# A change to a kernel

A Trainium2 kernel in raw Bass for eight cores. Each change is traced through the code before it is run; then its result is given, and at the end why.

## The inputs

The reference program's inputs, by name, type and shape, before any split over the cores:

~~~text
x: float32 [16, 128, 256]
ctx_2048: float32 [16, 128, 256]
L0_ffn_gate_w: float32 [8, 256]
L0_ffn_gate_b: float32 [8]
L0_ffn_w1: float32 [8, 512, 256]
L0_ffn_b1: float32 [8, 512]
L0_ffn_w2: float32 [8, 256, 256]
L0_ffn_b2: float32 [8, 256]
L1_xattn_Wh: float32 [2, 128, 128]
L1_xattn_wg_w: float32 [256, 256]
L1_xattn_wo_w: float32 [256, 256]
L1_xattn_gn_gamma: float32 [256]
L1_xattn_gn_beta: float32 [256]
L1_ffn_router_w: float32 [2048, 256]
L1_ffn_router_b: float32 [2048]
L1_ffn_expert_w: float32 [8, 256, 256]
L1_ffn_expert_b: float32 [8, 256]
L2_xattn_Wq: float32 [256, 256]
L2_xattn_bq: float32 [256]
L2_xattn_Wkv: float32 [256, 512]
L2_xattn_bkv: float32 [512]
L2_xattn_Wp: float32 [256, 256]
L2_xattn_bp: float32 [256]
L2_ffn_gate_w: float32 [1024, 256]
L2_ffn_gate_b: float32 [1024]
L2_ffn_val_w: float32 [1024, 256]
L2_ffn_val_b: float32 [1024]
L2_ffn_out_w: float32 [256, 1024]
L2_ffn_out_b: float32 [256]
L3_xattn_Wq: float32 [256, 2048]
L3_xattn_Wk: float32 [256, 512]
L3_xattn_Wv: float32 [256, 512]
L3_xattn_Wo: float32 [2048, 256]
L3_xattn_q_norm_w: float32 [128]
L3_xattn_k_norm_w: float32 [128]
L3_ffn_gate_w: float32 [8, 256]
L3_ffn_shared_gate_w: float32 [1, 256]
L3_ffn_shared_gate_up_w: float32 [1408, 256]
L3_ffn_shared_down_w: float32 [256, 704]
L3_ffn_w13: float32 [8, 352, 256]
L3_ffn_w2: float32 [8, 256, 176]
~~~

## The kernel

This version passes the check below. Parts that the changes do not touch are left out, as marked.

~~~python
from contextlib import ExitStack
from concourse import mybir
F32, BF16, F16, U32, F32R = mybir.dt.float32, mybir.dt.bfloat16, mybir.dt.float16, mybir.dt.uint32, mybir.dt.float32r
ALU = mybir.AluOpType
ACT = mybir.ActivationFunctionType
AX = mybir.AxisListType
CORES = 8
P = 128
BATCH, SEQ, D = 16, 128, 256
ROWS = SEQ // CORES
T = BATCH * ROWS // P
TOK = T * P
PER = P // ROWS
KB = D // P
CT = BATCH * SEQ
CTILES = CT // P
BANK = 512
EPS_LN = 1e-5
MAGIC = 1.5 * 2.0 ** 23
class Steps:
    def __init__(self, eng, sem):
        self.eng, self.sem, self.n = eng, sem, 0
# ... lines 23 to 31 left out
    at = [start]
# ... lines 33 to 46 left out
    take.at = at
    return take
def build(nc, d, out):
    ctx = ExitStack()
    with ctx:
# ... lines 52 to 60 left out
        ctxT_r = sb("ctxT_r", [P, KB, CT], F32R)
# ... lines 62 to 71 left out
        ps = ctx.enter_context(nc.psum_tensor("ps", [P, 8, BANK], F32))
        A_WORDS, B_WORDS, C_WORDS = 13056, 10304, 23700
        A = sb("arena_a", [P, A_WORDS])
# ... lines 75 to 77 left out
        with nc.sbuf_tensor("arena_c", [P, C_WORDS], F32) as C:
            pass
        C_r = sb("arena_c_r", [P, C_WORDS], F32R)
# ... lines 81 to 85 left out
        x_done = sem("x_done")
        ln_var, ln_rstd, ln_xn = sem("ln_var"), sem("ln_rstd"), sem("ln_xn")
        ln_tr, ln_ev = sem("ln_transposed"), sem("ln_copied")
        v_own, a_own, g_own = sem("v_own"), sem("a_own"), sem("g_own")
# ... lines 90 to 98 left out
        def x_final(eng, k):
            eng.wait_ge(*consts) if k == 0 else eng.wait_ge(x_done, k)
        def rsqrt_gpsimd(gs, to, mean_sq, scale, eps, at=0):
# ... lines 102 to 106 left out
        def statistics(vs, k):
# ... lines 108 to 113 left out
            for t in range(T):
                last = nc.vector.bn_aggr(out=bn_mv[:, t, :], in_=bn_st[:, t, :])
            last.then_inc(ln_var, 1)
        def ln_vector(vs, k):
            statistics(vs, k)
            vs.eng.wait_ge(ln_rstd, k + 1)
            for t in range(T):
                last = nc.vector.tensor_scalar(xn[:, t, :], x_res[:, t, :], bn_mv[:, t, 0:1], rstd[:, t:t + 1],
                                               ALU.subtract, ALU.mult)
            last.then_inc(ln_xn, 1)
        def ln_gpsimd(gs, k):
            gs.eng.wait_ge(ln_var, k + 1)
            rsqrt_gpsimd(gs, rstd[:, 0:T], bn_mv[:, 0:T, 1], 1.0, EPS_LN).then_inc(ln_rstd, 1)
# ... lines 127 to 135 left out
        def ln_scalar(act, k):
            act.wait_ge(ln_tr, ln_count(k))
            nc.scalar.activation(xnT[:].rearrange("p k t -> p (k t)"), ps[:, LN_BANK, :], ACT.Copy).then_inc(ln_ev, 1)
# ... lines 139 to 142 left out
        ctxT_in = load(0, sem("ctxT_in"), (ctxT[:, :, CT // 2:CT], d["ctxT"][:, :, CT // 2:CT]), order=0.5)
# ... lines 144 to 156 left out
        def l0_attention():
            PAIRS, PT = T * PER // 2, PER // 2
            PLACES = 3
# ... lines 160 to 168 left out
            q_made, sc_made, mx, ex, nm = sem("a0_q"), sem("a0_scores"), sem("a0_max"), sem("a0_exp"), sem("a0_normed")
            tr, cp_v, cp_a = sem("a0_prob_transposed"), sem("a0_copied_v"), sem("a0_copied_a")
            pv, masked = sem("a0_products"), sem("a0_values_masked")
            SC, TR, PV = 0, 4, 7
            TURN, PRODUCT = 2, 3
            FIRST_ROUND = PAIRS + TURN - 3
            def vector(vs):
# ... lines 176 to 181 left out
                for t in range(T):
                    for e in range(2):
                        last = nc.vector.tensor_scalar(q[:, t, e, :], x_res[:, t, :], bn_mv[:, t, 0:1], scale_eo[:, e, t:t + 1],
                                                       ALU.subtract, ALU.mult)
                    last.then_inc(q_made, 1)
                for i in range(PAIRS + PRODUCT):
# ... lines 188 to 193 left out
                    if 0 <= m < PAIRS:
                        eng.wait_ge(ex, m + 1)
                        vs.mark(nc.vector.reciprocal(rinv[:, m, :], sums[:, m, :]))
                        vs.wait()
                        for r in range(4):
                            to = prob[:, m % PLACES, r, :]
                            last = nc.vector.tensor_scalar(to, to, rinv[:, m, r:r + 1], None, ALU.mult)
                        last.then_inc(nm, 1)
# ... lines 202 to 208 left out
                eng.wait_ge(pv, PAIRS)
                nc.vector.tensor_tensor(x_res[:], x_res[:], ps[:, PV, :].rearrange("p (t c) -> p t c", t=T), ALU.add).then_inc(x_done, 1)
            def gpsimd(gs):
# ... lines 212 to 214 left out
                ln_gpsimd(gs, 0)
# ... lines 216 to 222 left out
            def scalar(ss):
                eng = ss.eng
                nc.scalar.activation(warm, ones[:, 0:1], ACT.Exp)
                for i in range(PAIRS + TURN):
                    if i < PAIRS:
                        eng.wait_ge(mx, i + 1)
                        after(eng, tr, i - PLACES + 1)
                        for r in range(4):
                            last = nc.scalar.activation(prob[:, i % PLACES, r, :],
                                                        ps[:, SC + 2 * (i % 2) + r // KB, r % KB * D:(r % KB + 1) * D], ACT.Exp,
                                                        bias=nmax[:, i, r:r + 1], accum_out=sums[:, i, r:r + 1])
                        last.then_inc(ex, 1)
                    n = i - TURN
                    if n >= 0:
                        eng.wait_ge(tr, n + 1)
                        after(eng, pv, n)
                        nc.scalar.activation(probT[:, 1, :, :].rearrange("p a b -> p (a b)"), ps[:, TR + 1, :], ACT.Copy).then_inc(cp_a, 1)
# ... lines 240 to 243 left out
            def tensor(ts):
# ... lines 245 to 250 left out
                def scores(i):
# ... lines 252 to 254 left out
                    after(eng, ex, i - 1)
# ... lines 256 to 270 left out
                def product(i):
# ... lines 272 to 280 left out
                    m.then_inc(pv, 1)
# ... lines 282 to 291 left out
        EXPERT_SEMS = {n: sem("experts_" + n) for n in ("logits", "diffs", "chosen", "split", "w_transposed", "w_copied", "ab",
                                                      "sigmoid", "w_rows", "y", "out")}
        def three(to, w, x, start, stop, **kw):
            (w_high_, w_low), (x_high_, x_low) = w, x
            for n, (a, b) in enumerate(((w_high_, x_high_), (w_high_, x_low), (w_low, x_high_))):
                m = nc.tensor.matmul(to, a, b, start=start and n == 0, stop=stop and n == 2, **kw)
            return m
# ... lines 299 to 301 left out
        def experts(name, k, weights, down, take_in, take, small_after, NB, E, act_scale, biased, done, blocks_done, between,
                    halves, parts_before, down_parts, split_early=None):
# ... lines 304 to 308 left out
            if biased:
# ... lines 310 to 318 left out
            place_f, diff = take([T, 2]), take([T, 9])
            ex, ex_sum, ex_rec, rw = take([T, 9]), take([T]), take([T]), take([T, 2])
# ... lines 321 to 324 left out
            AB, SLOTS, WE, OUT, MISC = 0, 3, 3, 4, LN_BANK
            logits, diffs, chosen, split, w_tr, w_cp, ab, sig, web, ym, om = EXPERT_SEMS.values()
            once = done + 1
            DEEP = 3
            x_h, x_l = halves([KB, TOK], F32R), halves([KB, TOK], F32R)
            w_h, w_l = split_early or (halves([DEEP, 2, KB, P], F32R), halves([DEEP, 2, KB, P], F32R))
# ... lines 331 to 337 left out
                if not down_parts:
                    return b + 1
                return b + 1 if b < 2 else max(4, 2 * b - 1)
            def w2_step(b):
                return min(2 * b + 4, NB + b + 1) if b > 0 else 3
            def is_rounded(eng, step):
# ... lines 344 to 351 stand in the diff
            def round_w2(eng, b):
                if b == 0:
                    eng.wait_ge(*w2_in)
                after(eng, om, block(b - DEEP + 1))
                nc.scalar.activation(w2_h[:, b % DEEP, :], w2[:, b, :], ACT.Copy).then_inc(rounded, 1)
            def rest_w(eng, b):
                is_rounded(eng, w_step(b))
                nc.gpsimd.tensor_tensor(w_l[:, b % DEEP], wab[:, :, :, b * P:(b + 1) * P], w_h[:, b % DEEP], ALU.subtract).then_inc(rests, 1)
            def rest_w2(eng, b):
                is_rounded(eng, w2_step(b))
                nc.gpsimd.tensor_tensor(w2_l[:, b % DEEP, :], w2[:, b, :], w2_h[:, b % DEEP, :], ALU.subtract).then_inc(rests, 1)
            def block(n):
                return blocks_done + n if n > 0 else 0
            def bias_parts(vs):
# ... lines 366 to 371 left out
                    vs.mark(nc.vector.tensor_tensor(b2_rest, b2, b2_parts[:, 0, :], ALU.subtract))
# ... lines 373 to 375 left out
                    vs.mark(nc.vector.tensor_tensor(b2_parts[:, 2, :], b2_rest, b2_parts[:, 1, :], ALU.subtract))
# ... lines 377 to 384 left out
            if split_early:
                FIRST_EXPERTS.update(vector=bias_parts, scalar=weights_rounded, gpsimd=weights_rests)
            def vector(vs):
# ... lines 388 to 390 left out
                nc.vector.tensor_tensor(x_l, xnT[:], x_h, ALU.subtract).then_inc(vector_parts, 1)
                eng.wait_ge(*small_in)
                eng.wait_ge(logits, once)
                got = ps[:, MISC, 0:T * E].rearrange("p (j e) -> p j e", j=T)
                if biased:
# ... lines 396 to 403 left out
                if biased:
                    nc.vector.tensor_tensor(diff[:, :, 0], top[:, :, 0], top[:, :, 1], ALU.subtract).then_inc(diffs, 1)
                else:
                    nc.vector.tensor_tensor(diff[:, :, 0:8], lg[:, :, 0:8], top[:, :, 0:1].broadcast_to([P, T, 8]), ALU.subtract)
                    nc.vector.tensor_tensor(diff[:, :, 8], top[:, :, 1], top[:, :, 0], ALU.subtract).then_inc(diffs, 1)
# ... lines 409 to 412 left out
                eng.wait_ge(chosen, once)
                if not biased:
                    vs.mark(nc.vector.tensor_reduce(ex_sum, ex[:, :, 0:8], axis=AX.X, op=ALU.add))
# ... lines 416 to 419 left out
                    vs.mark(nc.vector.tensor_tensor(rw[:, :, 1], ex[:, :, 8], ex_rec, ALU.mult))
                vs.wait()
                for w, n in ((w_one, 0), (w_two, 1)):
                    for j in range(T):
                        vs.mark(nc.vector.tensor_scalar(w[:, j, :], iota8[:], place_f[:, j, n:n + 1], rw[:, j, n:n + 1],
                                                        ALU.is_equal, ALU.mult))
# ... lines 426 to 431 stand in the diff
                vs.wait()
                vs.mark(nc.vector.tensor_copy(parts3[:, :, 1, :], rest))
                vs.wait()
                nc.vector.tensor_tensor(parts3[:, :, 2, :], rest, parts3[:, :, 1, :], ALU.subtract).then_inc(split, 1)
                for b in range(NB):
                    if between:
# ... lines 438 to 441 left out
                    if biased:
# ... lines 443 to 452 left out
                    if down_parts:
                        vs.mark(nc.vector.tensor_tensor(y[:, s, :], ps[:, WE, 0:TOK], v[:, s, :], ALU.mult))
                        vs.mark(nc.vector.tensor_tensor(y_h[:, s, :], ps[:, WE, 0:TOK], v[:, s, :], ALU.mult))
                        vs.wait()
                        nc.vector.tensor_tensor(y_l[:, s, :], y[:, s, :], y_h[:, s, :], ALU.subtract).then_inc(ym, 1)
                    else:
                        nc.vector.tensor_tensor(y[:, s, :], ps[:, WE, 0:TOK], v[:, s, :], ALU.mult).then_inc(ym, 1)
                eng.wait_ge(om, block(NB))
# ... lines 461 to 473 stand in the diff
                    if b + DEEP < NB:
                        rest_w(eng, b + DEEP)
                    if down_parts and b + 1 < NB:
                        rest_w2(eng, b + 1)
                    if between:
                        between.gpsimd(gs, b)
            def scalar(ss):
                eng = ss.eng
                if not split_early:
# ... lines 483 to 487 left out
                ln_scalar(eng, k)
                xnT_ready(eng, k)
                nc.scalar.activation(x_h, xnT[:], ACT.Copy).then_inc(rounded, 1)
                eng.wait_ge(diffs, once)
                if biased:
# ... lines 493 to 499 stand in the diff
                        eng.wait_ge(w_tr, once)
                        nc.scalar.activation(wT, ps[0:3 * E, MISC, BANK // 2:BANK // 2 + TOK // 2].bitcast(BF16), ACT.Copy).then_inc(w_cp, 1)
                    eng.wait_ge(ab, block(b + 1))
                    after(eng, ym, block(b - 1))
                    nc.scalar.activation(sg[:, b % 2, :], ps[:, AB + b % SLOTS, 0:TOK], ACT.Sigmoid, scale=act_scale,
                                         bias=ba_s[:, b:b + 1] if biased else 0.0).then_inc(sig, 1)
# ... lines 506 to 511 left out
            def tensor(ts):
# ... lines 513 to 524 left out
                def products(b):
                    after(eng, ym, block(b - SLOTS + 1))
                    eng.wait_ge(rests, rests_before + w_step(b))
                    eng.wait_ge(vector_parts, vector_before + (2 if biased else 1))
                    for n in range(2):
                        for kb in range(KB):
                            m = three(ps[:, AB + b % SLOTS, n * TOK:(n + 1) * TOK], [part[:, b % DEEP, n, kb, :] for part in (w_h, w_l)],
# ... lines 532 to 536 left out
                def down_(b):
# ... lines 538 to 540 left out
                    for j in range(T):
                        to = ps[:, OUT, j * D:(j + 1) * D]
                        if down_parts:
                            m = three(to, [part[:, b % 2, j * P:(j + 1) * P] for part in (y_h, y_l)], [part[:, b % DEEP, :] for part in (w2_h, w2_l)],
                                      b == 0 and j == 0, b == NB - 1, skip_group_check=True)
                            continue
                        m = nc.tensor.matmul(to, y[:, b % 2, j * P:(j + 1) * P], w2[:, b, :], start=b == 0 and j == 0,
                                             stop=b == NB - 1 and not biased, skip_group_check=True)
                        if b == NB - 1 and biased:
                            for n3 in range(3):
                                m = nc.tensor.matmul(to, wT[:, j * P:(j + 1) * P], b2_parts[:, n3, :], start=False, stop=n3 == 2,
# ... lines 552 to 555 left out
                eng.wait_ge(split, once)
# ... lines 557 to 561 left out
                eng.wait_ge(w_cp, once)
# ... lines 563 to 573 left out
        def l0_ffn():
            NB = 16
            W = carve(A, 0, A_WORDS)
# ... lines 577 to 580 left out
            parts = C_r[:, 0:8192].rearrange("p (l n k s w) -> p l s n k w", l=2, n=2, k=KB, s=8)[:, :, 5:8]
            return experts("m0", 1, (wab, first), (w2, second), take, take, 0, NB, 8, 1.702, True, 0, 0, KeysBetween,
                           carve(B_r, 2080, B_WORDS), (0, 0, 0), False, (parts[:, 0], parts[:, 1]))
        def l3_ffn():
            NB = 17
            SPLIT_WORDS = 6656
            W = carve(A, 0, A_WORDS)
# ... lines 588 to 592 left out
            return experts("m3", 7, (wab, first), (w2, second), take, carve(C, SPLIT_WORDS, C_WORDS), 6.5, NB, 9, 1.0, False, 1, 16, None,
                           carve(C_r, 0, SPLIT_WORDS), (17 + SPLIT3_PARTS, 16 + SPLIT3_PARTS, 3), True)
        def l1_attention():
# ... lines 596 to 599 left out
            ctx_nat = A[:, 2304:2304 + CTILES * D].rearrange("p (b c) -> p b c", b=BATCH)
# ... lines 601 to 631 left out
            def vector(vs):
# ... lines 633 to 664 left out
                for t in range(T):
                    last = nc.vector.bn_aggr(out=gn_mv[:, t, :], in_=gn_st[:, t, :])
                last.then_inc(var_made, 1)
# ... lines 668 to 677 left out
                for t in range(T):
                    eng.wait_ge(pr, t + 1)
                    last = nc.vector.tensor_tensor(x_res[:, t, :], x_res[:, t, :], ps[:, PR + t, 0:D], ALU.add)
                last.then_inc(x_done, 1)
# ... lines 682 to 689 left out
            def scalar(ss):
# ... lines 691 to 695 left out
                nc.scalar.activation(qT, both(Q), ACT.Copy).then_inc(copied, 1)
                keys_scalar(ss, 5, True)
                eng.wait_ge(made, Q2_MADE)
                nc.scalar.activation(q2T, both(Q2), ACT.Copy).then_inc(copied, 1)
# ... lines 700 to 702 left out
                nc.scalar.activation(sums_by_group, ps[:, ST, 0:H * P], ACT.Copy).then_inc(copied, 1)
# ... lines 704 to 709 left out
                nc.scalar.activation(mixed[:, 0, :, :].rearrange("p k c -> p (k c)"), ps[:, MIXED[0], :], ACT.Copy).then_inc(cc, 1)
# ... lines 711 to 802 left out
        def l1_ffn():
            E, O = 8, D
# ... lines 805 to 820 left out
            LG, EX, BI = 0, 0, 4
# ... lines 822 to 825 left out
            HALF = E // 2
            def vector(vs):
# ... lines 828 to 830 left out
                def two_largest(t):
# ... lines 832 to 856 left out
                    nc.vector.tensor_tensor(gap[:, t, :], m1[:, t, :], m2[:, t, :], ALU.subtract).then_inc(tm, 1)
                def mix(t):
                    eng.wait_ge(pm, t + 1)
                    for e in range(E):
# ... lines 861 to 864 left out
                        last = nc.vector.scalar_tensor_tensor(junk[:, 1, e, :], lg[:, t, e, :], 0.0, p1[:, t, :], op0=ALU.is_gt, op1=ALU.mult,
# ... lines 866 to 898 left out
                eng.sem_inc(x_done, 1)
            def gpsimd(gs):
# ... lines 901 to 903 left out
                for t in range(T):
                    eng.wait_ge(tm, 2 * t + 1)
                    for half in range(2):
                        l = lg[:, t, half * HALF:(half + 1) * HALF, :]
                        nc.gpsimd.tensor_tensor(l, l, m2[:, t, :].unsqueeze(1).broadcast_to([P, HALF, O]), ALU.subtract).then_inc(dm, 1)
            def scalar(ss):
# ... lines 910 to 918 left out
                for t in range(T):
                    eng.wait_ge(ct, t + 1)
                    after(eng, bm, t)
                    nc.scalar.activation(cT, ps[0:E, BI, 0:P], ACT.Copy).then_inc(cc, 1)
                    if t == 0:
                        for n in range(PAIRS):
                            eng.wait_ge(em, n + 1)
                            for e in range(2):
                                last = nc.scalar.activation(lg[:, 0, 2 * n + e, :], ps[:, EX + n, e * O:(e + 1) * O], ACT.Copy,
                                                            scale=c[:, 0, 2 * n + e:2 * n + e + 1])
                            last.then_inc(xa, 1)
# ... lines 930 to 1026 left out
        def keys_scalar(ss, u, first):
            eng = ss.eng
            if first:
# ... lines 1030 to 1033 left out
                nc.scalar.activation(staged(u, 0), a2_b_pairs(u), ACT.Copy).then_inc(kp0, 1)
            else:
                eng.wait_ge(kr1, u + 1)
                nc.scalar.activation(staged(u, 1), a2_b_pairs(u), ACT.Copy).then_inc(kp1, 1)
# ... lines 1038 to 1045 left out
        def keys_gpsimd(gs, u, first):
            eng = gs.eng
            if first:
                eng.wait_ge(kp0, u + 1)
                nc.gpsimd.tensor_tensor(a2_b_pairs(u), a2_b_pairs(u), staged(u, 0), ALU.subtract).then_inc(kr1, 1)
            else:
                eng.wait_ge(kp1, u + 1)
                nc.gpsimd.tensor_tensor(staged(u, 2), a2_b_pairs(u), staged(u, 1), ALU.subtract).then_inc(kp2, 1)
# ... lines 1054 to 1136 left out
        def values_vector(vs):
# ... lines 1138 to 1144 left out
            for kb in range(KB):
                vs.mark(nc.vector.tensor_scalar(a2_vT[:, kb, :], a2_vT[:, kb, :], a2_vrec[:, kb:kb + 1], MAGIC, ALU.mult, ALU.add))
                last = nc.vector.tensor_scalar(a2_wp[:, kb, :], a2_wp[:, kb, :], a2_vstep[:, kb:kb + 1], None, ALU.mult)
            last.then_inc(wp_ok, 1)
            vs.wait()
            nc.vector.tensor_scalar(a2_vq, a2_vT, MAGIC, None, ALU.subtract).then_inc(vq, 1)
        VFILL = 4
        def values_turn(n):
            nc.tensor.wait_ge(vq, 1)
            if n == 0:
                nc.tensor.wait_ge(kcp, CTILES)
                nc.tensor.wait_ge(kread, UNITS)
            after(nc.tensor, vt_cp, n - 1)
            for k in range(VFILL):
                for kb in range(KB):
                    c = n * VFILL + k
                    m = nc.tensor.transpose(banked(PROJ + n % 2, F16)[:, (k * KB + kb) * P:(k * KB + kb + 1) * P],
                                            a2_vq[:, kb, c * P:(c + 1) * P], ident_hf[:])
            m.then_inc(vt_tn, 1)
        def values_turned_scalar(ss, n):
            ss.eng.wait_ge(vt_tn, n + 1)
            nc.scalar.activation(a2_vi[:, n * VFILL:(n + 1) * VFILL, :].rearrange("p c e -> p (c e)"), banked(PROJ + n % 2, F16), ACT.Copy
                                 ).then_inc(vt_cp, 1)
        def l2_attention():
            LEVELS = 255.0
            N, HALVES, HALF, PLACES = H2 * T, 2, CT // 2, 3
            take = carve(C, SCR, C_WORDS)
            nT = take([2, CTILES, P], F16)
            ao, aT, o = take([T, D]), take([KB, TOK]), take([T, D])
            less = take([P], F16)
# ... lines 1175 to 1179 left out
            EXS = 3
            hi = carve(A, 6144, A_WORDS)
            ex = hi([EXS, CT])
            low = ex.rearrange("p a t -> p (a t)").bitcast(F16).rearrange("p (a t b) -> p a t b", a=EXS, b=2)[:, :, :, 0]
# ... lines 1184 to 1188 left out
            tt, pv, om = sem("a2_n_turned"), sem("a2_products"), sem("a2_out")
# ... lines 1190 to 1192 left out
            QU = UNITS
# ... lines 1194 to 1198 left out
            def rounded(gs, n):
# ... lines 1200 to 1204 left out
                for half, level in enumerate((first[:, j, h:h + 1], LEVELS)):
                    eng.wait_ge(em, HALVES * n + half + 1)
                    x = part(n, half, ex)
                    nc.gpsimd.tensor_scalar(x, x, level, MAGIC_LOW, ALU.mult, ALU.add).then_inc(nm[half], 1)
            def turned(n, half):
                c = CTILES // 2
                return nT[:, n % 2, half * c:(half + 1) * c, :].rearrange("p c q -> p (c q)").bitcast(F32)
            def copied_first(eng, n):
                eng.wait_ge(tt, HALVES * n + 1)
                after(eng, pv, n - 1)
                nc.vector.tensor_copy(turned(n, 0), ps[:, NT, :]).then_inc(ta[0], 1)
            def copied_second(eng, n):
                eng.wait_ge(tt, HALVES * n + 2)
                after(eng, pv, n - 1)
                nc.scalar.activation(turned(n, 1), ps[:, NT, :], ACT.Copy).then_inc(ta[1], 1)
# ... lines 1220 to 1223 left out
            def vector(vs):
# ... lines 1225 to 1234 left out
                nc.vector.tensor_scalar(a2_b[:, QU % 2, :, :], a2_a, MAGIC, MAGIC, ALU.add, ALU.subtract).then_inc(kint, 1)
                eng.wait_ge(zeroed, 3)
                for j in range(T):
                    eng.wait_ge(ktn, CTILES + j + 1)
                    to, src = q_rows(1, j)
                    nc.vector.tensor_copy(to, src).then_inc(qcp, 1)
                for i in range(N + 4):
                    if 0 <= i - 3 < N and (i - 3) % T == T - 1:
                        h = (i - 3) // T
                        eng.wait_ge(pv, i - 3 + 1)
                        nc.vector.tensor_copy(ao[:, :, h * E2:(h + 1) * E2], ps[:, PVB, 0:T * E2].rearrange("p (j e) -> p j e", e=E2)
                                              ).then_inc(om, 1)
                    if i < N:
# ... lines 1248 to 1253 left out
                    if 0 <= i - 1 < N:
                        copied_first(eng, i - 1)
                eng.wait_ge(nm[0], N)
# ... lines 1257 to 1268 left out
                nc.vector.tensor_tensor(x_res[:], x_res[:], o, ALU.add).then_inc(x_done, 1)
            def gpsimd(gs):
                eng = gs.eng
                eng.wait_ge(vq, 1)
                nc.gpsimd.memset(a2_qT.rearrange("p h t -> p (h t)"), 0.0).then_inc(zeroed, 1)
                ln_gpsimd(gs, 4)
# ... lines 1275 to 1280 stand in the diff
                eng.wait_ge(kint, QU + 1)
                after(eng, ktn, CTILES)
                for q in range(2):
                    last = nc.scalar.activation(a2_parts[QU % 2][:, :, q, :, :],
                                                a2_b_pairs(QU)[:, :, q, :].unsqueeze(2).broadcast_to([P, T * HPAIRS, 3, E2]), ACT.Copy)
                last.then_inc(qp, 1)
                eng.wait_ge(zeroed, 3)
                for j in range(T):
                    eng.wait_ge(ktn, CTILES + j + 1)
                    to, src = q_rows(0, j)
                    nc.scalar.activation(to, src, ACT.Copy).then_inc(kcp, 1)
                def exps(n, half):
# ... lines 1293 to 1296 left out
                    else:
                        nc.scalar.activation(less_first[:, j, h:h + 1], bias[:, n % 2, 0:1], ACT.Exp, scale=-1.0, bias=bias[:, n % 2, 1:2]
                                             ).then_inc(fm, 1)
                    nc.scalar.activation(part(n, half, ex), score(n, half), ACT.Exp, scale=sq[:, j, h:h + 1], bias=bias[:, n % 2, half:half + 1],
                                         accum_out=sums[:, j, h, half:half + 1]).then_inc(em, 1)
                for i in range(N + 1):
                    if i < N:
                        exps(i, 0)
# ... lines 1305 to 1313 stand in the diff
                    sizes_scalar(n, scratch)
            def tensor(ts):
                eng = ts.eng
                ln_tensor(eng, 4)
                xnT_ready(eng, 4)
                eng.wait_ge(vt_cp, CTILES // VFILL)
                project(QU, xnT, a2_wq)
                eng.wait_ge(qp, 1)
                for j in range(T):
                    after(eng, kcp, CTILES + j)
# ... lines 1324 to 1328 left out
                eng.wait_ge(kcp, CTILES + T)
# ... lines 1330 to 1338 left out
                def turn(n, half):
                    eng.wait_ge(nm[half], n + 1)
                    after(eng, ta[1 - half], n + half)
                    for c in range(CTILES // 2):
                        k = half * (CTILES // 2) + c
                        m = nc.tensor.transpose(banked(NT, F16)[:, c * P:(c + 1) * P], low[:, n % EXS, k * P:(k + 1) * P], ident_hf[:])
                    m.then_inc(tt, 1)
                def product(n):
# ... lines 1347 to 1352 left out
                    for c in range(CTILES):
                        v = a2_vi[:, c, h * E2:(h + 1) * E2]
                        nc.tensor.matmul(ps[:, PVB, c0:c0 + E2], nT[:, n % 2, c, :], v, start=c == 0, stop=False)
                        m = nc.tensor.matmul(ps[:, PVB, c0:c0 + E2], less, v, start=False, stop=c == CTILES - 1)
                    m.then_inc(pv, 1)
                for i in range(-1, N + 2):
                    if 0 <= i - 1 < N:
                        turn(i - 1, 0)
                    if i + 1 < N:
# ... lines 1362 to 1364 left out
                    if 0 <= i - 1 < N:
                        turn(i - 1, 1)
                    if i + 1 < N:
# ... lines 1368 to 1383 left out
        F2 = carve(A, 0, A_WORDS)
        f2_raw = F2([3, KB * HID])
        F2.at[0] = 11776
        F2_T = [F2([KB * HID], BF16), A[:, 0:HID].bitcast(BF16), A[:, HID:2 * HID].bitcast(BF16)]
# ... lines 1388 to 1397 left out
        f2_sums, f2_sizes, tern_made = sem("f2_sums"), sem("f2_sizes"), sem("f2_ternary")
        def sizes_scalar(n, scratch):
            nc.scalar.wait_ge(*raw_in)
            after(nc.scalar, f2_sums, n)
            nc.scalar.activation(scratch, f2_raw[:, n, :], ACT.Abs, accum_out=w_sum[:, n:n + 1]
                                 ).then_inc(f2_sums, 1)
        def l2_ffn():
            take = carve(A, 2 * HID, 11776)
# ... lines 1406 to 1417 left out
            GB, VB, HT, OUT, MISC = 3, 5, LN_BANK, 3, LN_BANK
# ... lines 1419 to 1421 left out
            def vector(vs):
# ... lines 1423 to 1433 left out
                for t in range(T):
                    last = nc.vector.tensor_scalar(x_int[:, t, :], xn[:, t, :], x_rec[:, t:t + 1], MAGIC, ALU.mult, ALU.add)
                vs.mark(last)
                vs.wait()
                nc.vector.tensor_scalar(xq, x_int, MAGIC, None, ALU.subtract).then_inc(xq_made, 1)
                def ternary(n, step):
# ... lines 1440 to 1442 left out
                    elif step == 1:
                        vs.mark(nc.vector.tensor_scalar(w, w, MAGIC, 1.0, ALU.subtract, ALU.min))
# ... lines 1445 to 1475 left out
                def quantised(t):
# ... lines 1477 to 1486 left out
                    nc.vector.tensor_scalar(hq, h_int, MAGIC, None, ALU.subtract).then_inc(hm, 1)
# ... lines 1488 to 1496 left out
                for b in range(KEYS3_BETWEEN):
                    keys3_vector(vs, b)
                    for step, *where in at.get(b, []):
                        step(*where)
                    if b == 10:
# ... lines 1502 to 1509 stand in the diff
            def scalar(ss):
                eng = ss.eng
                def turned(_):
                    eng.wait_ge(xq_tr, 1)
                    nc.scalar.activation(xqT, banked(MISC, BF16)[:, 0:KB * TOK].rearrange("p (k t) -> p k t", k=KB), ACT.Copy).then_inc(xq_cp, 1)
                def silu(t):
                    eng.wait_ge(am, t + 1)
                    after(eng, hm, t)
                    nc.scalar.activation(s_, a, ACT.Silu).then_inc(sm, 1)
                def hidden_turned(t):
# ... lines 1520 to 1527 stand in the diff
                    context3_round(eng, b + SLOTS3)
                    for step, t in at.get(b, []):
                        step(t)
            def tensor(ts):
                eng = ts.eng
                def sizes(_):
                    eng.wait_ge(f2_sums, 3)
# ... lines 1535 to 1573 left out
        H3, G3 = 16, 4
        EPS_RMS = 1e-6
        W3 = carve(B, 0, B_WORDS)
        a3_wk, a3_wv, a3_wq, a3_wo = W3([KB, G3 * P]), W3([KB, G3 * P]), W3([KB, H3 * P]), W3([H3, D])
        a3_in = load(4, sem("a3_weights"), (a3_wk, d["a3_wk"]), (a3_wv, d["a3_wv"]), (a3_wq, d["a3_wq"]), (a3_wo, d["a3_wo"]))
        K3 = carve(C, 0, C_WORDS)
        a3_kT, a3_val = K3([G3, CT]), K3([CTILES, G3 * P])
        a3_qT = K3([BATCH, H3, ROWS])
        shared_at = K3.at[0]
        k_sq, k_nat = K3([2, G3, P]), K3([2, G3, P])
        K3.at[0] = shared_at
        a3_probs, a3_probT = [K3([G3, P]) for _ in range(2)], K3([2, G3 * P])
        k_ss, k_rs = K3([CTILES, G3]), K3([CTILES, G3])
        w3_ok = VECTOR_PARTS
        FIRST3, LAST3, SLOTS3 = 2, 10, 3
# ... lines 1589 to 1598 stand in the diff
        def parts3_step(b):
# ... lines 1600 to 1617 stand in the diff
                after(eng, v3m, b - SLOTS3 + 1 if b - SLOTS3 >= FIRST3 else 0)
                nc.scalar.activation(x3_h[b % SLOTS3], ctxT[:, :, columns3(b)], ACT.Copy).then_inc(rounded3, 1)
        def context3_rest(eng, b):
            if FIRST3 <= b <= LAST3:
                eng.wait_ge(rounded3, ROUNDED3 + parts3_step(b))
                nc.gpsimd.tensor_tensor(ctxT_r[:, :, columns3(b)], ctxT[:, :, columns3(b)], x3_h[b % SLOTS3], ALU.subtract).then_inc(rests3, 1)
        def project3(to, b, w, w_high, w_low):
            if FIRST3 <= b <= LAST3:
# ... lines 1626 to 1632 stand in the diff
        k3m, k3_read, v3m, v3_cp = (sem("a3_" + s) for s in ("keys", "keys_read", "values", "values_copied"))
        k3_sq, k3_ss, k3_rs, k3_n = (sem("a3_key_" + s) for s in ("squares", "sums", "rsqrt", "normed"))
        k3_tn, k3_cp = sem("a3_keys_turned"), sem("a3_keys_copied")
        K3B, V3B, KT3B = 0, 1, 2
        def keys3_bank(b):
            return V3B if b == CTILES - LATE + 1 else K3B
        def keys3_turn(b):
            nc.tensor.wait_ge(k3_n, b + 1)
            after(nc.tensor, k3_cp, b)
            for g in range(G3):
                m = nc.tensor.transpose(ps[:, KT3B, g * P:(g + 1) * P], k_nat[:, b % 2, g, :], ident[:])
            m.then_inc(k3_tn, 1)
        def keys3_tensor(b):
            pe = nc.tensor
            if b == 0:
                pe.wait_ge(x_done, 5)
                pe.wait_ge(*a3_in)
            if b == CTILES - LATE + 1:
# ... lines 1651 to 1657 stand in the diff
            if b:
                keys3_turn(b - 1)
        LATE = 3
        def values3_tensor(b, bank):
            after(nc.tensor, v3_cp, b)
            m = project3(ps[:, bank, :], b, a3_wv, wv_h, wv_l)
            m.then_inc(v3m, 1)
        def values3_scalar(ss, b, bank):
            ss.eng.wait_ge(v3m, b + 1)
            nc.scalar.activation(a3_val[:, b, :], ps[:, bank, :], ACT.Copy).then_inc(v3_cp, 1)
        def keys3_copy(ss, b):
# ... lines 1669 to 1671 left out
            nc.scalar.activation(a3_kT[:, :, b * P:(b + 1) * P], ps[:, KT3B, :].rearrange("p (g e) -> p g e", g=G3), ACT.Copy, scale=qkw
                                 ).then_inc(k3_cp, 1)
        def keys3_scalar(ss, b):
            eng = ss.eng
            got = ps[:, keys3_bank(b), :].rearrange("p (g e) -> p g e", g=G3)
# ... lines 1677 to 1680 left out
            nc.scalar.activation(k_nat[:, b % 2, :, :], got, ACT.Copy).then_inc(k3_read, 1)
            if b < CTILES - LATE:
# ... lines 1683 to 1691 left out
        def keys3_gpsimd(gs, b):
# ... lines 1693 to 1695 left out
            rsqrt_gpsimd(gs, k_rs[:, b, :], k_ss[:, b, :], 1.0 / P, EPS_RMS, at=2 * G3).then_inc(k3_rs, 1)
            eng.wait_ge(k3_rs, b + 1)
            eng.wait_ge(k3_read, b + 1)
            nc.gpsimd.tensor_tensor(k_nat[:, b % 2, :, :], k_nat[:, b % 2, :, :], k_rs[:, b, :].unsqueeze(2).broadcast_to([P, G3, P]), ALU.mult
                                    ).then_inc(k3_n, 1)
        KEYS3_BETWEEN, LN3_AFTER = 11, 13
        def l3_attention():
            H, G = H3, G3
# ... lines 1704 to 1707 left out
            take = carve(C, K3.at[0], C_WORDS)
            q_ss, q_rs = take([G, GROUPS]), take([G, GROUPS])
            nmax, bias, sums, rinv = (take([GROUPS, G]) for _ in range(4))
            PROBS = 3
            probs = a3_probs + [take([G, P])]
            hi = carve(A, 8704, A_WORDS)
# ... lines 1714 to 1718 left out
            QB, SS, SC, TR, PV, OUT = 3, LN_BANK, 0, 2, 4, 6
# ... lines 1720 to 1723 left out
            def vector(vs):
                eng = vs.eng
                ln_vector(vs, 6)
                for b in range(KEYS3_BETWEEN, CTILES):
# ... lines 1728 to 1759 left out
                nc.vector.tensor_tensor(x_res[:], x_res[:], ps[:, OUT, :].rearrange("p (t c) -> p t c", t=T), ALU.add).then_inc(x_done, 1)
            def gpsimd(gs):
                eng = gs.eng
                ln_gpsimd(gs, 6)
                for b in range(KEYS3_BETWEEN, CTILES):
# ... lines 1765 to 1769 left out
            def scalar(ss):
                eng = ss.eng
                for b in range(KEYS3_BETWEEN, CTILES):
# ... lines 1773 to 1775 left out
                for n in range(QP):
                    if n == 2:
                        keys3_copy(ss, CTILES - 1)
                    eng.wait_ge(qm, n + 1)
                    nc.scalar.activation(qT[:, :, 2 * n:2 * n + 2, :].rearrange("p b h s -> p h b s"),
                                         ps[:, QB + n % 4, :].rearrange("p (h b s) -> p h b s", h=2, b=BATCH), ACT.Copy).then_inc(qc, 1)
                for n in range(2):
                    values3_scalar(ss, CTILES - LATE + n, LATE_BANKS[n])
                for i in range(GROUPS + 3):
                    if i == 1:
                        values3_scalar(ss, CTILES - 1, LATE_BANKS[0])
                    if i < GROUPS:
                        eng.wait_ge(bm, i + 1)
                        after(eng, tn, i - PROBS + 1)
                        for g in range(G):
                            last = nc.scalar.activation(probs[i % PROBS][:, g, :], ps[:, SC + i % 2, g * P:(g + 1) * P], ACT.Exp,
                                                        scale=q_rs[:, g, i:i + 1], bias=bias[:, i, g:g + 1], accum_out=sums[:, i, g:g + 1])
                        last.then_inc(em, 1)
                    n = i - 3
                    if n >= 0:
                        eng.wait_ge(om, n + 1)
                        nc.scalar.activation(oT[:, :, 2 * n:2 * n + 2, :].rearrange("p h b s -> p b h s"),
                                             ps[:, PV + n % 2, :].rearrange("p (b h s) -> p b h s", b=2, h=H), ACT.Copy).then_inc(oc, 1)
            def tensor(ts):
# ... lines 1800 to 1830 left out
                eng.wait_ge(k3_cp, CTILES)
# ... lines 1832 to 1845 left out
                def product(i):
                    eng.wait_ge(pc, i + 1)
                    after(eng, oc, i - 1)
                    if i == 0:
                        eng.wait_ge(v3_cp, CTILES)
# ... lines 1851 to 1901 left out
        def _(sp):
            done = 0
            for layers_done, _, semaphore, pairs in sorted(loads, key=lambda l: l[:2]):
                if layers_done > done:
                    done = int(layers_done)
                    sp.wait_ge(x_done, done)
                if layers_done == 4.5:
                    sp.wait_ge(ktn, CTILES + T)
                if layers_done == 6.5:
                    sp.wait_ge(A3_QUERIES, 8)
                    sp.wait_ge(v3_cp, CTILES)
                for to, source in pairs:
                    sp.dma_start(to, source).then_inc(semaphore, 16)
            sp.wait_ge(x_done, len(parts))
# ... lines 1916 to 1989 left out
    return np.concatenate(cores, axis=1)
~~~

## The check

Each version is built for the chip and then run in the instruction-level simulator with its race detector on. The run must end, and the outputs must be finite and agree with the reference within bounds. A version can fail by a data race, a semaphore race, a deadlock, NaN or inf, wrong values, a read of memory that it has not written, or a refusal by the build. The simulator fills memory that was never written with NaN and refuses most reads of bytes that still belong to an earlier tile. The race detector takes semaphore waits and drains, with what follows from them, as order. Queue order serves between TensorE's matmuls and transposes, except in the row-tile case below; on another engine it does not order a compute instruction's write after an earlier compute instruction's read, whatever the distance. It also counts as data races, when nothing orders them, two engines on one PSUM bank and 32-partition quadrant, reads included; two matmuls from different row tiles of one tiling mode into one bank and quadrant; and two Pool instructions in which different Q7 cores both read or both write the same 16 partitions, the cores being counted from each operand's start partition. A wait on an engine's compute instruction covers its earlier compute instructions. Most reads of SBUF or PSUM bytes last written under another tensor's name are refused, padding included.

## Change 1, to the kernel above

~~~diff
--- before.py
+++ after.py
@@ -344,8 +344,6 @@
                 eng.wait_ge(rounded, rounded_before + step + (step > BEFORE_X))
             def round_w(eng, b):
                 if b == 0:
-                    if not split_early:
-                        eng.wait_ge(x_done, k)
                     eng.wait_ge(*weights_in)
                 after(eng, ab, block(b - DEEP + 1))
                 nc.scalar.activation(w_h[:, b % DEEP], wab[:, :, :, b * P:(b + 1) * P], ACT.Copy).then_inc(rounded, 1)
@@ -426,6 +424,8 @@
                 vs.wait()
                 vs.mark(nc.vector.tensor_tensor(we[:, :, 0:8], w_one, w_two, ALU.add))
                 vs.wait()
+                if not biased:
+                    eng.wait_ge(chosen, once + 1)
                 vs.mark(nc.vector.tensor_copy(parts3[:, :, 0, :], we))
                 vs.wait()
                 vs.mark(nc.vector.tensor_tensor(rest, we, parts3[:, :, 0, :], ALU.subtract))
@@ -461,13 +461,13 @@
                 nc.vector.tensor_tensor(x_res[:], x_res[:], ps[:, OUT, :].rearrange("p (t c) -> p t c", t=T), ALU.add).then_inc(x_done, 1)
             def gpsimd(gs):
                 eng = gs.eng
-                ln_gpsimd(gs, k)
                 if not split_early:
                     rest_w(eng, 0)
                     rest_w(eng, 1)
                     if down_parts:
                         rest_w2(eng, 0)
                     rest_w(eng, 2)
+                ln_gpsimd(gs, k)
                 if between and not split_early:
                     between.zero()
                 for b in range(NB):
@@ -493,7 +493,7 @@
                     nc.scalar.activation(rw[:, :, 0], diff[:, :, 0], ACT.Sigmoid)
                     nc.scalar.activation(rw[:, :, 1], diff[:, :, 0], ACT.Sigmoid, scale=-1.0).then_inc(chosen, 1)
                 else:
-                    nc.scalar.activation(ex, diff, ACT.Exp)
+                    nc.scalar.activation(ex, diff, ACT.Exp).then_inc(chosen, 1)
                     nc.scalar.activation(we[:, :, 8], lg[:, :, 8], ACT.Sigmoid).then_inc(chosen, 1)
                 for b in range(NB):
                     if b == 1:
@@ -1275,6 +1275,8 @@
                 nc.gpsimd.memset(less, -float(BASE)).then_inc(zeroed, 1)
                 for n in range(N):
                     rounded(gs, n)
+                weights3_rest(eng)
+                context3_rest(eng, FIRST3)
             def scalar(ss):
                 eng = ss.eng
                 ln_scalar(eng, 4)
@@ -1305,9 +1307,10 @@
                         exps(i, 1)
                     if i:
                         copied_second(eng, i - 1)
-                eng.wait_ge(pv, N)
-                scratch = nT[:, 0, :, :].rearrange("p c q -> p (c q)")
+                weights3_round(eng, (pv, N))
+                scratch = A[:, A_WORDS - 1280:A_WORDS - 256].bitcast(F16)
                 sizes_scalar(0, scratch)
+                context3_round(eng, FIRST3)
                 eng.wait_ge(atr, 1)
                 nc.scalar.activation(aT, ps[:, 0, :].rearrange("p (k t) -> p k t", k=KB), ACT.Copy).then_inc(acp, 1)
                 for n in (1, 2):
@@ -1502,8 +1505,6 @@
                         eng.sem_inc(x_done, 1)
             def gpsimd(gs):
                 ln_gpsimd(gs, 5)
-                weights3_rest(gs.eng)
-                context3_rest(gs.eng, FIRST3)
                 for b in range(KEYS3_BETWEEN):
                     keys3_gpsimd(gs, b)
                     context3_rest(gs.eng, b + SLOTS3)
@@ -1520,8 +1521,6 @@
                     eng.wait_ge(ht, t + 1)
                     after(eng, om, t)
                     nc.scalar.activation(hqT, banked(HT, BF16).rearrange("p (k t) -> p k t", k=HB), ACT.Copy).then_inc(hc, 1)
-                weights3_round(eng)
-                context3_round(eng, FIRST3)
                 at = {2: [(turned, 0)], 3: [(silu, 0)], 6: [(hidden_turned, 0), (silu, 1)], 8: [(hidden_turned, 1)]}
                 for b in range(KEYS3_BETWEEN):
                     keys3_scalar(ss, b)
@@ -1589,10 +1588,11 @@
         assert SPLIT3_PARTS == 2 + LAST3 - FIRST3 + 1
         def place3(at, shape):
             return carve(C_r, at, C_WORDS)(shape, F32R)
-        late_val, late_q, free3 = G3 * CT + (LAST3 + 1) * G3 * P, 18688, K3.at[0]
-        wk_h, wk_l = (place3(late_val + n * KB * G3 * P, [KB, G3 * P]) for n in range(2))
-        wv_h = place3(late_q, [KB, G3 * P])
-        wv_l = [place3(at, [G3 * P]) for at in (late_val + 2 * KB * G3 * P, late_q + KB * G3 * P)]
+        late_q, free3 = 18688, K3.at[0]
+        late_k = C_r[:, 0:G3 * CT].rearrange("p (g b w) -> p b g w", g=G3, b=CTILES)[:, LAST3 + 1:CTILES]
+        wk_h, wk_l = late_k[:, 0:KB], late_k[:, KB:2 * KB]
+        wv_h = place3(late_q, [KB, G3, P])
+        wv_l = [late_k[:, 2 * KB], place3(late_q + KB * G3 * P, [G3, P])]
         x3_h = [place3(at, [KB, P]) for at in (late_q + (KB + 1) * G3 * P, free3, free3 + KB * P)]
         rounded3, rests3 = EXPERT_ROUNDED, EXPERT_PARTS
         ROUNDED3, RESTS3 = 17, 16
@@ -1600,18 +1600,19 @@
             return 3 + b - FIRST3
         def columns3(b):
             return slice(b * P, (b + 1) * P)
-        def weights3_round(eng):
-            eng.wait_ge(x_done, 5)
-            eng.wait_ge(f2_sums, 3)
+        def groups3(x):
+            return x.rearrange("p k (g e) -> p k g e", g=G3)
+        def weights3_round(eng, products_done):
             eng.wait_ge(*a3_in)
-            nc.scalar.activation(wk_h, a3_wk, ACT.Copy).then_inc(rounded3, 1)
-            nc.scalar.activation(wv_h, a3_wv, ACT.Copy).then_inc(rounded3, 1)
+            nc.scalar.activation(wk_h, groups3(a3_wk), ACT.Copy).then_inc(rounded3, 1)
+            eng.wait_ge(*products_done)
+            nc.scalar.activation(wv_h, groups3(a3_wv), ACT.Copy).then_inc(rounded3, 1)
         def weights3_rest(eng):
             eng.wait_ge(rounded3, ROUNDED3 + 1)
-            nc.gpsimd.tensor_tensor(wk_l, a3_wk, wk_h, ALU.subtract).then_inc(rests3, 1)
+            nc.gpsimd.tensor_tensor(wk_l, groups3(a3_wk), wk_h, ALU.subtract).then_inc(rests3, 1)
             eng.wait_ge(rounded3, ROUNDED3 + 2)
             for kb in range(KB):
-                last = nc.gpsimd.tensor_tensor(wv_l[kb], a3_wv[:, kb, :], wv_h[:, kb, :], ALU.subtract)
+                last = nc.gpsimd.tensor_tensor(wv_l[kb], groups3(a3_wv)[:, kb], wv_h[:, kb], ALU.subtract)
             last.then_inc(rests3, 1)
         def context3_round(eng, b):
             if FIRST3 <= b <= LAST3:
@@ -1626,7 +1627,8 @@
                 nc.tensor.wait_ge(rests3, RESTS3 + parts3_step(b))
             for kb in range(KB):
                 if FIRST3 <= b <= LAST3:
-                    m = three(to, (x3_h[b % SLOTS3][:, kb, :], ctxT_r[:, kb, columns3(b)]), (w_high[:, kb, :], w_low[kb]), kb == 0, kb == KB - 1)
+                    m = three(to.rearrange("p (g e) -> p g e", g=G3), (x3_h[b % SLOTS3][:, kb, :], ctxT_r[:, kb, columns3(b)]), (w_high[:, kb], w_low[kb]),
+                              kb == 0, kb == KB - 1)
                 else:
                     m = nc.tensor.matmul(to, ctxT[:, kb, columns3(b)], w[:, kb, :], start=kb == 0, stop=kb == KB - 1)
             return m
@@ -1651,7 +1653,7 @@
                 pe.wait_ge(v3_cp, CTILES - LATE)
             else:
                 after(pe, k3_read, b - 1 if b == CTILES - LATE + 2 else b)
-            m = project3(ps[:, keys3_bank(b), :], b, a3_wk, wk_h, [wk_l[:, kb, :] for kb in range(KB)])
+            m = project3(ps[:, keys3_bank(b), :], b, a3_wk, wk_h, [wk_l[:, kb] for kb in range(KB)])
             m.then_inc(k3m, 1)
             if b < CTILES - LATE:
                 values3_tensor(b, V3B)
~~~

### Trace

1. Diff, hunk by hunk.
 - `round_w`: loses `wait_ge(x_done, k)` when not `split_early`. This touches l3_ffn only (k=7).
 - Expert `vector`: new `wait_ge(chosen, once + 1)` before `we` is copied.
 - Expert `gpsimd`: `ln_gpsimd` goes behind the first `rest_w` calls.
 - Expert `scalar`: the Exp now also increments `chosen`.
 - l2_attention `gpsimd`: gains `weights3_rest` and `context3_rest(FIRST3)`.
 - l2_attention `scalar`: gains `weights3_round(eng, (pv, N))` and `context3_round(FIRST3)`; `scratch` moves from `nT` to A.
 - l2_ffn `gpsimd` and `scalar`: lose those calls.
 - Placement: `wk_h`, `wk_l` and `wv_l[0]` move into the late columns of the `a3_kT` area. `wv_h` and `wv_l[1]` keep their addresses and gain a group dim.
 - Helpers and `project3`: grouped shapes, and waits on `x_done` 5 and `f2_sums` 3 removed.

2. l3_ffn rounding before `x_done` 7. T=2 and TOK=256. `carve(C_r, 0, 6656)` gives x_h 0..512, x_l 512..1024, w_h (3·2·2·128 = 1536 words) 1024..2560, w_l 2560..4096. Other halves stay below 6656. `a3_kT` is [4, 2048], words 0..8192, so every one of them lies inside it. Can a score matmul still read it? ACT's last attention trip is i=GROUPS+2, n=GROUPS-1, with `eng.wait_ge(om, n + 1)`, so it waits for the last output product. That product needs the last probabilities, hence the last scores. The wait covers the earlier TensorE instructions, so the scores are finished before ACT reaches `round_w(0)`. Pool's `w_l` writes follow `is_rounded`, which inherits that order. The removed wait was redundant for these bytes.

3. What else hung on that wait? `wait_ge(*weights_in)` and the `w2_in` wait in `round_w2` stay and guard the loaded data. Later ACT writes, `x_h` among them, come after `ln_scalar`, whose `ln_tr` follows the vector engine's LayerNorm of the finished `x_res`.

4. Pool order in l3_ffn. `rest_w(0)`, `rest_w(1)`, `rest_w2(0)` and `rest_w(2)` need only ACT's roundings, with w_step(0)=1, w_step(1)=2, w2_step(0)=3 and w_step(2)=max(4,3)=4. The last trip's steps are unchanged. ACT's early calls (lines 483 to 487) are left out, but they stand before `ln_scalar`, and the steps are numbered without x_h up to BEFORE_X. Pool then serves `ln_var`. ACT waits for the LayerNorm only after its roundings, so no cycle forms. The increments of `rests` keep their order.

5. `chosen`. l0_ffn has done=0 and raises it to 1. l3_ffn has done=1, so once=2: Exp makes 2, Sigmoid makes 3. The vector engine waits for 2, reads `ex`, then waits for 3 before `tensor_copy(parts3[:, :, 0, :], we)`. `we[:, :, 8]` is complete there, and the DVE add into `we[:, :, 0:8]` touches other bytes. Both increments come from one strictly ordered engine, so the value 2 can only mean Exp. The biased case never waits for 2.

6. New weight views. LAST3+1=11 and CTILES=16 give five column blocks, at g·2048 + b·128 for b=11..15. wk_h takes blocks 11 and 12, wk_l 13 and 14, `wv_l[0]` 15: [128,2,4,128], again, and [128,4,128]. `groups3(a3_wk)` is [128,2,4,128], so shapes agree. In `project3`, `to` becomes [128,4,128], 512 fp32 in one bank, and each moving operand is [128,4,128]. Both have contiguous 128-element runs, partitions come from dim 0, and all four operands are F32R. Late blocks are written and read under the name `arena_c_r`.

7. When does `a3_kT` take the columns back? Trip 0 writes no block and a middle trip, b=5, block 4; neither reaches 11. `keys3_copy(11)` writes block 11 after the turn of tile 11, issued after key tile 12's matmul. Split weights are used for the last time at b=10, by keys and then `values3_tensor(10)`. Those precede that turn in TensorE order, and its semaphore covers them. Blocks 12 to 15 are later still.

8. Are the new places dead in l2_attention when written? `wk_h` is written after `for i in range(N + 1)`, so after every exps call, and so after every score matmul. `wk_l` waits for `ROUNDED3 + 1`, which inherits this. If blocks 11 to 14 held keys, their readers are done. `a2_vi`, `nT` and `less` are still live for the last products, and the carving of `a2_vi` and SCR is left out. `wv_h`, `wv_l` and x3_h[2] come after `wait_ge(pv, N)`, so product readers are done by then.

9. x3_h[2]. `context3_round(2)` uses 2%3=2, at 22656+256=22912..23168. Might `ao` or `o` be there? SCR is left out. The printed takes from SCR are nT 2048, ao, aT and o 512 each, less 64, 3648 words in all. No printed line places them on 22912. `v3m` needs no wait there, since the count is 0.

10. `scratch`. A_WORDS-1280 = 11776 and A_WORDS-256 = 12800: 1024 words, 2048 F16 elements. F2_T[0] starts at 11776, and the carve at 6144 fits f2_raw [3, 2·1024] with HID=1024, so the element counts match. `ex` [3, 2048] runs 6144..12288, so scratch overlaps the last 512 words of slot 2. Can a transpose still read `low` there? `weights3_round` waits for `(pv, N)` before `sizes_scalar(0, scratch)`, and the last product is after all turns on TensorE. Pool's roundings precede the turns through `nm`. Words 12288..12800 could belong to a `hi` buffer in lines 1184 to 1188, which are left out. Keeping scratch in `nT` could instead have overwritten `wv_h`.

11. Later sizes and F2_T[0]. Trips n=1 and 2 write scratch again. The ternary weights need `f2_sums` 3, so the vector writer of that place comes after all three. `f2_raw` is guarded by `raw_in`.

12. Counts and cycles in the moved preparation. `rounded3` starts at 17: wk 18, wv 19, context tile 2 at 20, since parts3_step(2)=3. `rests3` starts at 16: 17, 18, 19. At b=10 the step is 11, so 28 and 27. l3_ffn's bases 17+11 and 16+11 stay right with SPLIT3_PARTS=11. Pool blocks on 18, 19 and 20 only after its last `rounded(gs, N-1)`. ACT delivers them before `wait_ge(atr, 1)` and needs only `a3_in`, `pv` and `raw_in`, the last loaded at 4. None waits for Pool beyond what it has done.

13. The dropped `x_done` 5. `context3_round(3)` writes x3_h[0] at 20224..20480 after `keys3_scalar(0)`, which waits on a key matmul behind `pe.wait_ge(x_done, 5)`. `context3_rest(2)` writes `ctxT_r` columns 256..384 while l2_attention finishes. Earlier projection readers precede the scores, and Pool has waited on `em`.

14. Weighing. The printed lines close most of the orderings examined. The riskiest new access is the scratch write at A 11776..12800 over the tail of `ex` slot 2, closed by `eng.wait_ge(*products_done)` with `(pv, N)`. A data race on a left-out buffer in A or C is the leftover risk. The forecast is that the version should pass.

Verdict before the run: it passes the check (chance of passing: 75 in 100).

### Result

The version passed the check. It also gave the right result on a Trainium2 chip.

## Why change 1 passed

A near version failed with a data race:

~~~text
RaceCondition: Single-core race (core 0)
WRITE(arena_a) without proper synchronization with prior op WRITE(arena_a) which is Activation instruction #287, but this WRITE is only synchronized with Activation instructions through #285.
Prior Instruction I-4677 : ACT Activation wait:S[f2_sums]>=2 out=[dt.float32@arena_a_set+6144:[[13056, 128], [1, 2048]], dt.float32@arena_c_set+23302:[[23700, 128], [1, 1]]] in=[dt.float32@arena_a_set+4096:[[13056, 128], [1, 2048]], 0, 1, 0] func=ActivationFunctionType.Abs  update:S[f2_sums]++1
[cut]
~~~

From that version to this one:

~~~diff
--- before.py
+++ after.py
@@ -1309,5 +1309,5 @@
                         copied_second(eng, i - 1)
                 weights3_round(eng, (pv, N))
-                scratch = ex[:, 0, :]
+                scratch = A[:, A_WORDS - 1280:A_WORDS - 256].bitcast(F16)
                 sizes_scalar(0, scratch)
                 context3_round(eng, FIRST3)
~~~

The easiest place to break is the throwaway output of `sizes_scalar`, now that it lies in arena A. `scratch = A[:, A_WORDS - 1280:A_WORDS - 256].bitcast(F16)` is words 11776 to 12800. That is where `F2.at[0] = 11776` puts `F2_T[0]`, and `take = carve(A, 2 * HID, 11776)` in `l2_ffn` ends there. No buffer from that carve can overlap it. The ternary weights there need the sizes, and TensorE reaches them behind `eng.wait_ge(f2_sums, 3)`. The lines that write the weights are left out. The tail of `ex` under the scratch is dead after the wait for `(pv, N)`.

The near version used `ex[:, 0, :]`, words 6144 to 8192, inside the `l2_ffn` carve of 2048 to 11776. The message names the third `Abs`: input at 4096, output at 6144, waiting for `f2_sums` 2, ACT instruction #287. A later write to arena A was ordered only through #285. It is likely a first write to an `l2_ffn` buffer, which had no reason to wait for the sizes; the message does not name it.

The deciding rule comes from the check and the message: except between TensorE's matmuls and transposes, where queue order serves (the row-tile case apart), a write over a discarded output still needs an order after it, by a semaphore wait or drain or what follows from one.

The trace in hindsight. The forecast was right. Step 11 decided it: "The ternary weights need `f2_sums` 3". Step 10 placed the scratch correctly at 11776 to 12800, over 512 words of `ex`. Step 14 credits `(pv, N)`, which orders only earlier accesses. The near version's race came from a later writer, and the trace never set the scratch against `carve(A, 2 * HID, 11776)`. Left-out lines or a guess carried step 9 on `SCR`, step 10 on `nT` overwriting `wv_h`, step 11 on the ternary writer, and step 12 on when `raw_in` is loaded. The result settles the doubts over words 12288 to 12800, and over 22912 to 23168, as far as the detector sees.

To carry over. When a discarded output moves to a new arena place, check who writes those words next as well as who read them last, and find the wait that puts that writer after the last discarded write.
